# A change to a kernel

A Trainium2 kernel in raw Bass. Each change is traced through the code before it is run; then its result is given, and at the end why.

## The inputs

From the reference program:

~~~python
kernel_name = 'mk_early_fusion_d2_tok_img512_r4_e7622a'
~~~

The reference program's inputs, by name, type and shape:

~~~text
x: float32 [16, 3, 96, 96]
txt: float32 [16, 512, 128]
L0_tok_w: float32 [128, 768]
L0_tok_b: float32 [128]
L0_attn_W1: float32 [128, 640]
L0_attn_b1: float32 [640]
L0_attn_W2: float32 [256, 128]
L0_attn_b2: float32 [128]
L0_attn_gamma: float32 [2, 128]
L0_attn_beta: float32 [2, 128]
L0_attn_norm_scale: float32 []
L0_ffn_W_router: float32 [128, 32]
L0_ffn_b_router: float32 [32]
L0_ffn_W_up: float32 [8, 128, 341]
L0_ffn_b_up: float32 [8, 341]
L0_ffn_W_down: float32 [32, 341, 128]
L0_ffn_b_down: float32 [32, 128]
L1_attn_Wqkv: float32 [384, 128]
L1_attn_gamma: float32 [384]
L1_attn_beta: float32 [384]
L1_attn_Wproj: float32 [128, 128]
L1_attn_bproj: float32 [128]
L1_ffn_ln_scale: float32 [128]
L1_ffn_ln_bias: float32 [128]
L1_ffn_shared_in_w: float32 [512, 128]
L1_ffn_shared_out_w: float32 [128, 256]
L1_ffn_shared_out_b: float32 [128]
L1_ffn_expert_in_w: float32 [512, 128]
L1_ffn_expert_out_weight: float32 [8, 128, 256]
L1_ffn_expert_out_bias: float32 [8, 128]
L1_ffn_group_gate_w: float32 [2, 128]
L1_ffn_expert_gate_w: float32 [8, 128]
L1_ffn_group_bias: float32 [2]
L1_ffn_expert_bias: float32 [8]
~~~

## The kernel

This version passes the check below. Parts that the changes do not touch are left out, as marked.

~~~python
import concourse.bass as bass
from concourse import mybir
from contextlib import ExitStack
import numpy as np
F32 = mybir.dt.float32
BF16 = mybir.dt.bfloat16
I32 = mybir.dt.int32
F32R = mybir.dt.float32r
ALU = mybir.AluOpType
ACT = mybir.ActivationFunctionType
AX = mybir.AxisListType
B = 16
P = 128
TEXT = 512
PATCHES = 36
S = TEXT + PATCHES
NT = B * S
HALF = S // 2
ROPE = S // 2
# ... lines 20 to 24 left out
SEGP = -(-SEG // 32) * 32
# ... lines 26 to 37 left out
HEADS = 8
HD = 16
# ... lines 40 to 48 left out
    at = 0
# ... lines 50 to 64 left out
def layernorm(nc, k, H, XN, variants, tag, gain=None):
    sets = NGRP
    with ExitStack() as st:
        sb = lambda n, s, d: st.enter_context(nc.sbuf_tensor(f"{tag}_{n}", s, d))
# ... lines 69 to 91 left out
        def _(pe):
# ... lines 93 to 110 left out
            def broadcast(i, vg):
                v, g = divmod(vg, NGRP)
# ... lines 113 to 134 left out
        def _(act):
            act.wait_ge(eps_set, eps0 + nv)
            for i in range(sets):
                for n in range(8):
                    g, j = divmod(n, 2)
                    c = 8 * i + n
                    act.wait_ge(centred, centred0 + c + 1)
                    last = nc.scalar.activation(tokens(XN, i, g, j), xc_ps[c % 3][:, 0:HALF], ACT.Copy)
# ... lines 143 to 148 left out
                for v, (a, _) in enumerate(variants):
                    nc.scalar.activation(rstd[v][:], var_ps[:, 0:HALF], ACT.Sqrt, bias=eps[v][:], scale=a).then_inc(std_done, 1)
# ... lines 151 to 170 left out
        def _(dve):
# ... lines 172 to 186 left out
            def scale(i):
# ... lines 188 to 205 left out
            for t in range(1, sets + 1):
                if t < sets:
                    invert(t)
                scale(t - 1)
def load_inputs(nc, x, k, H):
    with ExitStack() as st:
        sem = lambda n: nc.alloc_semaphore(f"in_{n}")
# ... lines 213 to 220 left out
        half = B * PATCHES // 2
        Hb = H[:, 0:NT].rearrange("p (b s) -> p b s", b=B)
        block = st.enter_context(nc.Block())
        consts = [("center", "center"), ("mean_rows", "mean_rows"), ("pick_row", "pick_row"), ("cols", "cols"),
                  ("ident", "ident"), ("W1", "W1"), ("W2", "W2"), ("same_expert", "same_expert"),
                  ("earlier_group", "earlier_group"), ("router", "router"), ("group_row", "group_row"), ("lanes", "lanes")]
        @block.sync
        def _(sp):
# ... lines 229 to 236 left out
            for part in range(3):
                r = slice(32 * part, 32 * part + 1)
# ... lines 239 to 244 left out
        def _(act):
# ... lines 246 to 249 left out
            for j in range(2):
                act.wait_ge(embedded, j + 1)
                nc.scalar.activation(Hb[:, 8 * j:8 * j + 8, 0:PATCHES],
                                     emb[j][:, 0:half].rearrange("p (b s) -> p b s", b=8),
                                     ACT.Identity, bias=k["cols"][:, at:at + 1]).then_inc(evacuated, 1)
        @block.tensor
        def _(pe):
            pe.wait_ge(img_in, 32)
            for j in range(2):
                for t in range(TOK_K):
                    last = nc.tensor.matmul(emb[j][:, 0:half], tok_w[:, t, :], patches[:, t, j * half:(j + 1) * half],
# ... lines 261 to 278 left out
def gated_attention(nc, k, x, H, HN, moe_d):
    used = []
    with ExitStack() as st:
        sb = lambda n, s, d=F32: st.enter_context(nc.sbuf_tensor(f"ga_{n}", s, d))
        ps = lambda n, s: st.enter_context(nc.psum_tensor(f"ga_{n}", s, F32))
        sem = lambda n: used.append(nc.alloc_semaphore(f"ga_{n}")) or used[-1]
# ... lines 285 to 310 left out
        met, hs_low, qk_low, w_cut = sem("met"), sem("hs_low"), sem("qk_low"), sem("w_cut")
# ... lines 312 to 319 left out
        def half(t, b, j):
# ... lines 321 to 337 left out
        def _(pe):
            def project(p, col0):
                for j in range(2):
                    last = split_matmul(nc, misc[:, j, 0:HALF], [w[:, col0:col0 + P] for w in W1p],
                                        [part[:, j * HALF:(j + 1) * HALF] for part in hs[p]], True, True)
                return last
            def project_base(b, p):
                pe.wait_ge(hs_low, b + 1)
                project(p, 2 * EXPAND).then_inc(base_ps, 1)
            def project_u(b, p, e):
# ... lines 348 to 351 left out
                project(p, e * P).then_inc(u_ps, 1)
            def project_v(b, p, tails):
                if tails:
                    pe.wait_ge(v_sb, 2 * b + 1)
                    tiles = [(tail0, tail, 0, 0), (ROPE + tail0, tail, 0, 1)]
                else:
                    pe.wait_ge(u_sb, 2 * b + 2)
                    tiles = [(m0, P, t // 2, t % 2) for t, m0 in enumerate((0, P, ROPE, ROPE + P))]
                for m0, rows, bank, side in tiles:
# ... lines 361 to 372 left out
            def score(b, p, g, first=False):
                j, mt = divmod(g, 3)
# ... lines 375 to 379 left out
                for side in range(2):
                    m = slice(side * ROPE + m0, side * ROPE + m0 + rows)
# ... lines 382 to 384 left out
            def weigh(b, p, g, first=False):
                j, mt = divmod(g, 3)
# ... lines 387 to 439 left out
        def _(act):
# ... lines 441 to 461 left out
            def kernel_of(b, g, first=False):
                j, mt = divmod(g, 3)
# ... lines 464 to 505 left out
        def _(pool):
# ... lines 507 to 510 left out
            def make(b, p, n, first=False):
# ... lines 512 to 515 left out
                pool.sem_inc(met, 1)
                flat = base[:].rearrange("p a b -> p (a b)")
                for dst in ((q, q_parts[p][0]), (key, key_parts[p][0]))[n]:
                    last = nc.gpsimd.tensor_scalar(dst[:], flat, col("gamma", n), col("beta", n), ALU.mult, ALU.add)
# ... lines 520 to 556 left out
        def _(dve):
            def rotate(b, g, first=False):
                j, mt = divmod(g, 3)
# ... lines 560 to 617 left out
        sb = lambda n, s, d=F32: st.enter_context(nc.sbuf_tensor(n, s, d))
# ... lines 619 to 628 left out
def token_rows(nc, k, XN, L, rows_d):
    with ExitStack() as st:
        sb = lambda n, s, d=F32: st.enter_context(nc.sbuf_tensor(f"tr_{n}", s, d))
        ps = lambda n, s: st.enter_context(nc.psum_tensor(f"tr_ps_{n}", s, F32))
        sem = lambda n: st.enter_context(nc.semaphore(f"tr_s_{n}"))
# ... lines 634 to 637 left out
        kept, logits, logits_out, turned, copied = (
            sem(n) for n in ("kept", "logits", "logits_out", "turned", "copied"))
# ... lines 640 to 643 left out
        def _(act):
            act.sem_inc(logits_out, 1)
            at, _ = COLS["router_b"]
            with act.Fori(0, NGRP) as i:
                for g in range(NGRP):
                    act.wait_ge(turned, 4 * i + g + 1)
                    nc.scalar.activation(xs[g % 2][:], XN[:, bass.ds((g * NGRP + i) * S, S)], ACT.Copy).then_inc(kept, 1)
# ... lines 651 to 654 left out
        def _(pe):
            pe.sem_inc(turned, 2)
            with pe.Fori(0, NGRP) as i:
                for g in range(NGRP):
# ... lines 659 to 668 left out
                    for t in range(4):
                        nc.tensor.transpose(row_ps[g % 2][:, 0, t * P:(t + 1) * P], xs[g % 2][:, t * P:(t + 1) * P], k["ident"][:])
                    nc.tensor.transpose(row_ps[g % 2][0:tail, 1, 0:P], xs[g % 2][:, 4 * P:S], k["ident"][:]).then_inc(turned, 1)
        @block.vector
        def _(dve):
            dve.sem_inc(copied, 2)
            nc.vector.memset(L[:, SEG:SEGP], 0.0)
            with dve.Fori(0, NGRP) as i:
                for g in range(NGRP):
                    n = 4 * i + g
                    dve.wait_ge(turned, n + 3)
# ... lines 680 to 695 left out
def choose_tokens(nc, k, x, L, rows_d, slots_d, gather_idx, scatter_idx):
    with ExitStack() as st:
        sb = lambda n, s, d=F32: st.enter_context(nc.sbuf_tensor(f"ct_{n}", s, d))
        ps = lambda n, s: st.enter_context(nc.psum_tensor(f"ct_ps_{n}", s, F32))
        sem = lambda n: st.enter_context(nc.semaphore(f"ct_s_{n}"))
        NB32 = SEGP // 32
        T = sb("turned", [P, SEGP])
        PR = sb("probs", [P, SEGP])
        V = sb("order", [P, SEGP])
# ... lines 705 to 732 left out
        (step, exps, counted, summed, probs_out, desc_done, rounds_known, id_ready, id_sent, lists_in, lists_f,
         turned, extra, met, id_free) = (sem(n) for n in ("step", "exps", "counted", "summed", "probs_out", "desc_done", "rounds_known",
                                            "id_ready", "id_sent", "lists_in", "lists_f", "turned", "extra", "met", "id_free"))
# ... lines 736 to 754 left out
        def _(dve):
# ... lines 756 to 766 left out
            link(nc.vector.tensor_reduce(mx[:], T3, AX.X, ALU.max))
            link(nc.vector.tensor_tensor(T3, T3, mx[:].unsqueeze(2).broadcast_to([P, NB32, 32]), ALU.subtract))
            dve.wait_ge(exps, 1)
            link(nc.vector.tensor_reduce(sm[:], T3, AX.X, ALU.add))
# ... lines 771 to 784 left out
            link(nc.vector.tensor_single_scalar(V[:].bitcast(I32), PR[:].bitcast(I32), LOW, ALU.logical_shift_right))
            link(nc.vector.tensor_copy(keys[:], V[:].bitcast(I32)))
# ... lines 787 to 802 left out
            link(nc.vector.reduce_max(n_left_f[:], blk_ps[:], AX.X))
# ... lines 804 to 812 left out
            link(nc.vector.scalar_tensor_tensor(V[:], PR[:], thr, desc[:], ALU.is_ge, ALU.mult))
            nc.vector.tensor_scalar(mark[:], PR[:], thr, None, ALU.is_gt, ALU.add, accum_out=n_gt[:]).then_inc(counted, 1)
            dve.wait_ge(counted, N1 + 1)
            link(nc.vector.scalar_tensor_tensor(V[:], mark[:], 4096.0, V[:], ALU.mult, ALU.add))
# ... lines 817 to 827 left out
            link(nc.vector.reduce_max(n_round_f[:], blk_ps[:], AX.X))
# ... lines 829 to 835 left out
            with dve.Fori(0, steps) as i:
                for p in range(2):
                    at = s1 + (i * 2 + p) * 6
                    nc.vector.max(top[p][:], V[:]).then_inc(step, 1)
                    dve.wait_ge(step, at + 1)
                    nc.vector.tensor_single_scalar(ok[:], top[p][:], 4096.0, ALU.is_gt)
                    nc.vector.match_replace(V[:], top[p][:], V[:], -1.0).then_inc(step, 1)
# ... lines 843 to 861 left out
            dve.wait_ge(turned, 1)
# ... lines 863 to 869 left out
        def _(act):
            act.wait_ge(step, 3)
            nc.scalar.activation(T[:], T[:], ACT.Exp).then_inc(exps, 1)
            for i in range(EARLY):
# ... lines 874 to 876 left out
                nc.scalar.activation(junk[:], keys[:, ON_DVE:SEGP], ACT.Sign, bias=trial[:], scale=-1.0, accum_out=signs[:]).then_inc(by_act, 1)
        @block.tensor
        def _(pe):
# ... lines 880 to 889 left out
            nc.tensor.matmul(blk_ps[:], open_[:], k["ident"][:], start=True, stop=True).then_inc(summed, 1)
# ... lines 891 to 899 left out
            nc.tensor.matmul(blk_ps[:], n_blk[:], k["ident"][:], start=True, stop=True).then_inc(summed, 1)
            pe.wait_ge(lists_f, 1)
            for o, tiles in enumerate(PAIR_TILES):
                for t, (p0, s0, n) in enumerate(tiles):
                    last = nc.tensor.matmul(idx_ps[p0:p0 + n, 2 * o + t, :], lst[:, s0:s0 + n], k["ident"][0:NE, 0:NE], start=True, stop=True)
            last.then_inc(turned, 1)
        @block.sync
        def _(sp):
# ... lines 908 to 910 left out
            for g in range(NGRP):
                q0 = slice(32 * g, 32 * g + 32)
# ... lines 913 to 920 left out
        def _(pool):
# ... lines 922 to 924 left out
            with pool.Fori(0, steps) as i:
                for p in range(2):
                    pool.wait_ge(id_ready, 2 * i + p + 1)
                    pool.sem_inc(met, 1)
# ... lines 929 to 934 left out
def run_experts(nc, k, x, gather_idx, scatter_idx, rows_d, y_d):
    with ExitStack() as st:
        sb = lambda n, s, d=F32: st.enter_context(nc.sbuf_tensor(f"ex_{n}", s, d))
        ps = lambda n, s: st.enter_context(nc.psum_tensor(f"ex_ps_{n}", s, F32))
        sem = lambda n: st.enter_context(nc.semaphore(f"ex_s_{n}"))
# ... lines 940 to 953 left out
        turned, xt_out, up_done, hid_done, y_done, y_out, y_free, met_act = (
            sem(n) for n in ("turned", "xt_out", "up_done", "hid_done", "y_done", "y_out", "y_free", "met_act"))
# ... lines 956 to 994 left out
        def _(pe):
            def turn(q, r, o, nth):
# ... lines 997 to 1001 left out
                for n, t in enumerate(range(3) if o == 0 else range(3, PTILES)):
                    last = nc.tensor.transpose(xt_ps[o][:, n * P:(n + 1) * P], rows[r][:, t, 0:P], k["ident"][:])
                last.then_inc(turned, 1)
# ... lines 1005 to 1038 left out
        def _(act):
# ... lines 1040 to 1042 left out
            with act.Fori(0, PAIRS // STEP) as i:
                for m in range(STEP):
                    q = i * STEP + m
                    for o in range(2):
                        e = 2 * q + o
                        act.wait_ge(turned, e + 1)
                        act.wait_ge(up_done, 6 * q - 6 + 24)
                        if o == 0:
                            nc.scalar.activation(xt[m % 2][:, 0:LEAD], xt_ps[0][:, 0:LEAD], ACT.Copy).then_inc(xt_out, 1)
                        else:
                            nc.scalar.activation(xt[m % 2][:, LEAD:PTILES * P], xt_ps[1][:, 0:PTILES * P - LEAD], ACT.Copy).then_inc(xt_out, 1)
# ... lines 1054 to 1071 left out
def add_rows(nc, k, H, y_d):
    with ExitStack() as st:
        sem = lambda n: st.enter_context(nc.semaphore(f"ar_{n}"))
        NBUF = 4
        rows = [[st.enter_context(nc.sbuf_tensor(f"ar_rows{p}{q}", [P, 5, P], F32)) for q in range(2)] for p in range(NBUF)]
        out_ps = [st.enter_context(nc.psum_tensor(f"ar_ps{p}", [P, 2, 512], F32)) for p in range(NBUF)]
        turned, summed, joined = sem("turned"), sem("summed"), sem("joined")
# ... lines 1079 to 1082 left out
        def _(sp):
            sp.sem_inc(turned, NBUF)
            with sp.Fori(0, B // NBUF) as i:
                for p in range(NBUF):
                    c = NBUF * i + p
                    sp.wait_ge(turned, c + 1)
# ... lines 1089 to 1093 left out
        def _(pool):
            with pool.Fori(0, B // NBUF) as i:
                for p in range(NBUF):
                    pool.wait_ge(loaded[p], 64 * i + 64)
                    for n, t in ((P, slice(0, 4)), (tail, slice(4, 5))):
# ... lines 1099 to 1101 left out
        def _(pe):
            pe.sem_inc(summed, NBUF)
            with pe.Fori(0, B // NBUF) as i:
                for p in range(NBUF):
# ... lines 1106 to 1108 left out
                    for t in range(4):
                        nc.tensor.transpose(out_ps[p][:, 0, t * P:(t + 1) * P], rows[p][0][:, t, :], k["ident"][:])
                    nc.tensor.transpose(out_ps[p][:, 1, 0:tail], rows[p][0][0:tail, 4, :], k["ident"][0:tail, 0:tail]).then_inc(turned, 1)
        @block.vector
        def _(dve):
            with dve.Fori(0, B // NBUF) as i:
                for p in range(NBUF):
                    c = NBUF * i + p
                    dve.wait_ge(turned, NBUF + c + 1)
                    for at, n, bank in ((0, 4 * P, 0), (4 * P, tail, 1)):
                        hb = H[:, bass.ds(c * S + at, n)]
                        last = nc.vector.tensor_tensor(hb, hb, out_ps[p][:, bank, 0:n], ALU.add)
                    last.then_inc(summed, 1)
MAGIC = float(1 << 23)
UPWARD = 1.0 + 2.0 ** -23
def spiking_attention(nc, k, x, H):
    with ExitStack() as st:
        sb = lambda n, s, d=F32: st.enter_context(nc.sbuf_tensor(f"sa_{n}", s, d))
        QKV = sb("qkv", [P, 3, NT])
        scale = sb("scale", [P, 3])
        shift = sb("shift", [P, 3])
        with ExitStack() as lnst:
            XN = lnst.enter_context(nc.sbuf_tensor("XN3", [P, NT], F32))
            layernorm(nc, k, H, XN, [(1.0, 1e-5)], "ln3")
            project_qkv(nc, k, x, XN, QKV, scale, shift)
        attend(nc, k, x, H, QKV, scale, shift)
def project_qkv(nc, k, x, XN, QKV, scale, shift):
    with ExitStack() as st:
        sb = lambda n, s, d=F32: st.enter_context(nc.sbuf_tensor(f"pq_{n}", s, d))
        sem = lambda n: st.enter_context(nc.semaphore(f"pq_s_{n}"))
# ... lines 1139 to 1147 left out
        w_in, cut, clipped, spiked, projected, kept, counted, met, stats_done, std_done = (
            sem(n) for n in ("w_in", "cut", "clipped", "spiked", "projected", "kept", "counted", "met", "stats", "std"))
# ... lines 1150 to 1170 left out
        def _(act):
            act.sem_inc(kept, NQ)
            with act.Fori(0, B // NQ) as i:
                for m in range(NQ):
                    for t in range(3):
                        n = 3 * (NQ * i + m) + t
                        act.wait_ge(projected, n + 2)
                        act.sem_inc(met, 1)
                        nc.scalar.activation(QKV[:, t, bass.ds((NQ * i + m) * S, S)].rearrange("p (a b) -> p a b", a=2),
                                             q_ps[(3 * m + t) % NQ][:, :, 0:HALF], ACT.Copy).then_inc(kept, 1)
            act.wait_ge(stats_done, 1)
            nc.scalar.activation(tmp[:], mv[:, :, 1], ACT.Sqrt, bias=eps[:], scale=1.0).then_inc(std_done, 1)
        @block.vector
        def _(dve):
            dve.wait_ge(w_in, 16)
            for part in range(3):
                nc.vector.tensor_copy(w3[:, part, :], w[:]).then_inc(cut, 1)
                dve.wait_ge(cut, 2 * part + 1)
                nc.vector.tensor_tensor(w[:], w[:], w3[:, part, :], ALU.subtract).then_inc(cut, 1)
                dve.wait_ge(cut, 2 * part + 2)
            nc.vector.memset(eps[:], 1e-5).then_inc(cut, 1)
            def spike(c, p):
                xb = XN[:, bass.ds(c * S, S)]
                nc.vector.tensor_scalar(xb, xb, 4.0, 0.0, ALU.min, ALU.max).then_inc(clipped, 1)
                dve.wait_ge(clipped, c + 1)
                dve.wait_ge(projected, 3 * c - 2)
                dve.sem_inc(met, 1)
                nc.vector.tensor_scalar(xb, xb, UPWARD, MAGIC, ALU.mult, ALU.add).then_inc(spiked, 1)
                dve.wait_ge(spiked, 2 * c + 1)
                nc.vector.tensor_scalar(spikes[p][:], xb, MAGIC, None, ALU.subtract).then_inc(spiked, 1)
            def count(c, m):
                for t in range(3):
                    n = 3 * c + t
                    dve.wait_ge(kept, NQ + n + 1)
                    dve.sem_inc(met, 1)
                    for j in range(2):
                        last = nc.vector.bn_stats(stats[:, t, bass.ds(2 * c + j, 1), :].rearrange("p a b -> p (a b)"),
                                                  QKV[:, t, bass.ds(c * S + j * HALF, HALF)])
                    last.then_inc(counted, 1)
            def first_spike(c, p):
                xb = XN[:, c * S:(c + 1) * S]
                nc.vector.tensor_scalar(xb, xb, 4.0, 0.0, ALU.min, ALU.max).then_inc(clipped, 1)
                dve.wait_ge(clipped, c + 1)
                nc.vector.tensor_scalar(xb, xb, UPWARD, MAGIC, ALU.mult, ALU.add).then_inc(spiked, 1)
                dve.wait_ge(spiked, 2 * c + 1)
                nc.vector.tensor_scalar(spikes[p][:], xb, MAGIC, None, ALU.subtract).then_inc(spiked, 1)
            first_spike(0, 0)
            with dve.Fori(0, B // NQ - 1) as i:
                for m in range(NQ):
                    spike(NQ * i + m + 1, (m + 1) % 2)
                    count(NQ * i + m, m)
            for m in range(NQ):
                c = B - NQ + m
                if c + 1 < B:
                    spike(c + 1, (m + 1) % 2)
                count(c, m)
            dve.wait_ge(counted, 3 * B)
            for t in range(3):
                last = nc.vector.bn_aggr(mv[:, t, :], stats[:, t].rearrange("p a b -> p (a b)"))
            last.then_inc(stats_done, 1)
            dve.wait_ge(std_done, 1)
            g0, b0 = COLS["bn_gamma"][0], COLS["bn_beta"][0]
            nc.vector.reciprocal(tmp[:], tmp[:]).then_inc(cut, 1)
            dve.wait_ge(cut, 8)
            nc.vector.tensor_tensor(scale[:], tmp[:], k["cols"][:, g0:g0 + 3], ALU.mult).then_inc(cut, 1)
            dve.wait_ge(cut, 9)
            nc.vector.tensor_tensor(tmp[:], mv[:, :, 0], scale[:], ALU.mult).then_inc(cut, 1)
            dve.wait_ge(cut, 10)
            nc.vector.tensor_tensor(shift[:], k["cols"][:, b0:b0 + 3], tmp[:], ALU.subtract).then_inc(cut, 1)
def attend(nc, k, x, H, QKV, scale, shift):
    with ExitStack() as st:
        sb = lambda n, s, d=F32: st.enter_context(nc.sbuf_tensor(f"at_{n}", s, d))
        sem = lambda n: st.enter_context(nc.semaphore(f"at_s_{n}"))
# ... lines 1244 to 1257 stand in the diff
        ident = sb("ident", [P, P], BF16)
        out_r = [sb(f"out_r{j}", [P, QA + j * QR]) for j in range(2)]
        out_s = [sb(f"out_s{j}", [P, QA + j * QR], BF16) for j in range(2)]
        w = out_r[1][:, 0:P]
        w3 = sb("w3", [P, 3, P], BF16)
        headmask = sb("headmask", [P, HEADS])
        four = sb("four", [P, 1])
        up_scale = sb("up_scale", [P, 3])
        up_shift = sb("up_shift", [P, 3])
        slot = [st.enter_context(nc.psum_tensor(f"at_slot{n}", [P, 2, 512], F32)) for n in range(3)]
        out_ps = [st.enter_context(nc.psum_tensor(f"at_out{j}", [P, 512], F32)) for j in range(2)]
        (w_in, cut, q_rect, k_rect, v_rect, q_lift, k_lift, v_lift, q_spiked, q_ready, k_ready, v_ready, sum_ready, s_ps, by_dve, by_act,
         o_done, vt_ps, v_pos, v_neg, out_relu, out_lift, out_spiked, proj_ps, resid, ready, met, met_act, met_pe) = (sem(n) for n in (
            "w_in", "cut", "q_rect", "k_rect", "v_rect", "q_lift", "k_lift", "v_lift", "q_spiked", "q_ready", "k_ready", "v_ready", "sum_ready",
            "scores", "by_dve", "by_act", "o_done", "vt", "v_pos", "v_neg", "out_relu", "out_lift", "out_spiked", "proj", "resid", "ready",
            "met", "met_act", "met_pe"))
# ... lines 1274 to 1285 stand in the diff
                for m in range(3):
                    body(3 * i + m + 1, (m + 1) % 3, False, False)
            for b in range(B - 3, B):
                body(b, b % 3, False, b == B - 1)
        @block.sync
        def _(sp):
            sp.dma_start(w, x["wproj"]).then_inc(w_in, 16)
            sp.dma_start(headmask[:], x["headmask"]).then_inc(w_in, 16)
        @block.tensor
        def _(pe):
            def score(b, m, T, half, first=False):
                n = STEPS * b + T
                if half == 0 and T == 0:
                    pe.wait_ge(q_ready, b + 1)
                    pe.wait_ge(k_ready, b + 1)
                if not first:
                    if half == 0:
# ... lines 1303 to 1315 stand in the diff
                                                    ks[m][:, t * P:t * P + rows_of(t)], qm[m][:, 2 * g:2 * g + 2, 2 * QA:S], start=True, stop=True)
                last.then_inc(s_ps, 1)
            def weigh(b, m, T):
                n = STEPS * b + T
                if T == 0:
# ... lines 1321 to 1359 stand in the diff
                        score(*ahead(b, m, T, 1), 1)
# ... lines 1361 to 1374 stand in the diff
            batches(pe, steps_of)
            project(B - 1, 1)
        @block.scalar
        def _(act):
            def clip_high(b, m, T, first=False):
                n = STEPS * b + T
# ... lines 1381 to 1398 stand in the diff
                act.wait_ge(o_done, STEPS * b + (KT if j == 0 else STEPS))
                act.wait_ge(sum_ready, b + 1)
                if not (isinstance(b, int) and b == 0):
                    act.wait_ge(out_spiked, 2 * b + j - 1)
                act.sem_inc(met_act, 1)
                nc.scalar.activation(out_r[j][:], out_ps[j][:, 0:width(j)], ACT.Relu, bias=vsum[m][:], scale=float(HD) ** -0.5).then_inc(out_relu, 1)
            def steps_of(b, m, first, final):
                for T in range(STEPS):
                    clip_high(b, m, T, first)
                    if T == 0 and not first:
                        out_rectify(b - 1, (m + 2) % 3, 1)
                    if T == 2 and not (isinstance(b, int) and b + 2 >= B):
                        rectify(b + 2, Q, q_rect)
                    if T == 3 and not (isinstance(b, int) and b + 2 >= B):
# ... lines 1413 to 1421 stand in the diff
                rectify(b, Q, q_rect)
                rectify(b, K, k_rect)
                rectify(b, V, v_rect)
            negative_values(0, 0)
            batches(act, steps_of)
            out_rectify(B - 1, (B - 1) % 3, 1)
        def lift(eng, dst, of, by):
            return eng.tensor_scalar(dst, of, by, MAGIC, ALU.mult, ALU.add)
        def settle(eng, dst, of):
            return eng.tensor_scalar(dst, of, MAGIC + 4.0, MAGIC, ALU.min, ALU.subtract)
        def mask(eng, m, h):
            return eng.tensor_scalar(qm[m][:, h, :], qs[:], headmask[:, h:h + 1], 1.0, ALU.mult, ALU.mult)
        @block.gpsimd
        def _(pool):
            def lift_queries(b):
                pool.wait_ge(q_rect, b + 1)
                lift(nc.gpsimd, raw(Q, b), raw(Q, b), 1.0).then_inc(q_lift, 1)
            def keys(b):
                pool.wait_ge(k_rect, b + 1)
                lift(nc.gpsimd, raw(K, b), raw(K, b), 1.0).then_inc(k_lift, 1)
                pool.wait_ge(k_lift, b + 1)
                if b > 2:
                    pool.wait_ge(s_ps, 2 * STEPS * (b - 2))
                settle(nc.gpsimd, ks[b % 3][:], raw(K, b)).then_inc(k_ready, 1)
            def values(b):
                pool.wait_ge(v_rect, b + 1)
                lift(nc.gpsimd, raw(V, b), raw(V, b), 1.0).then_inc(v_lift, 1)
                pool.wait_ge(v_lift, b + 1)
# ... lines 1450 to 1456 stand in the diff
                    if b > 2:
                        pool.wait_ge(s_ps, 2 * STEPS * (b - 2))
                for h in heads:
# ... lines 1460 to 1468 stand in the diff
            values(0)
            lift_queries(1)
            keys(1)
            pool.wait_ge(q_ready, 1)
            masks(1, range(HEADS))
# ... lines 1474 to 1489 stand in the diff
                n = STEPS * b + T
# ... lines 1491 to 1514 stand in the diff
                    dve.wait_ge(q_ready, b)
# ... lines 1516 to 1521 stand in the diff
                dve.sem_inc(met, 1)
                settle(nc.vector, out_s[j][:], out_r[j][:]).then_inc(out_spiked, 1)
            def residual(b, j):
                dve.wait_ge(proj_ps, 2 * b + j + 1)
                hb = H[:, bass.ds(b * S + j * QA, width(j))]
                at, _ = COLS["proj_b"]
                dve.sem_inc(met, 1)
                nc.vector.scalar_tensor_tensor(hb, out_ps[j][:, 0:width(j)], k["cols"][:, at:at + 1], hb, ALU.add, ALU.add).then_inc(resid, 1)
# ... lines 1530 to 1548 stand in the diff
                nc.vector.memset(vv[m][:], 0.0)
                nc.vector.memset(vsum[m][:], 0.0)
                nc.vector.memset(slot[m][:], 0.0)
            for j in range(2):
                nc.vector.memset(out_ps[j][:], 0.0)
            nc.vector.tensor_scalar(up_scale[:], scale[:], UPWARD, None, ALU.mult)
            nc.vector.tensor_scalar(up_shift[:], shift[:], UPWARD, None, ALU.mult).then_inc(ready, 1)
            nc.vector.tensor_copy(ident[:], k["ident"][:])
            dve.wait_ge(w_in, 32)
            dve.wait_ge(ready, 1)
            settle_queries(0)
            dve.wait_ge(q_spiked, 1)
            for h in range(HEADS):
                last = mask(nc.vector, 0, h)
            last.then_inc(q_ready, 1)
            settle_queries(1)
            for part in range(3):
                nc.vector.tensor_copy(w3[:, part, :], w).then_inc(cut, 1)
                dve.wait_ge(cut, 2 * part + 1)
                nc.vector.tensor_tensor(w, w, w3[:, part, :], ALU.subtract).then_inc(cut, 1)
                dve.wait_ge(cut, 2 * part + 2)
            dve.sem_inc(ready, 1)
            sum_values(0, 0)
            positive_values(0, 0)
            batches(dve, steps_of)
            settle_out(B - 1, 1)
            residual(B - 1, 1)
def last_ffn(nc, k, x, H, out):
    with ExitStack() as st:
        sb = lambda n, s, d=F32: st.enter_context(nc.sbuf_tensor(f"ff_{n}", s, d))
        F = sb("tokens", [P, NTP])
        layernorm(nc, k, H, F, [(1.0 + 1e-5, 1e-10)], "ln4")
        comb = sb("comb", [P, TILES, NEX])
        cnt = sb("cnt", [P, TILES, NEX + 1])
        shapes = {"expert_in": [P, 4 * P], "shared_in": [P, 4 * P], "expert_out": [P, 2, NEX * P], "shared_out": [P, 2, P],
                  "out_bias": [NEX + 1, P]}
        high = {n: sb(f"{n}_high", s, F32R) for n, s in shapes.items()}
        low = {n: sb(f"{n}_low", s, F32R) for n, s in shapes.items()}
        route_tokens(nc, k, x, F, comb, cnt, high, low)
        mix_experts(nc, k, H, F, comb, cnt, high, low, out)
def route_tokens(nc, k, x, F, comb, cnt, high, low):
    with ExitStack() as st:
        sb = lambda n, s, d=F32: st.enter_context(nc.sbuf_tensor(f"rt_{n}", s, d))
        sem = lambda n: st.enter_context(nc.semaphore(f"rt_s_{n}"))
        gates = sb("gates", [P, 10])
        weights = {n: sb(n, list(t.shape)) for n, t in high.items()}
        NB = 4
        fb = [sb(f"chunk{p}", [P, CH]) for p in range(NB)]
        GL = sb("logits", [P, TILES, 10])
        s, ns, mx, tot = (sb(n, [P, TILES]) for n in ("second", "first", "max", "total"))
        es, tmp, pr, sel = (sb(n, [P, TILES, 4]) for n in ("chosen", "tmp", "probs", "sel"))
        beats = sb("beats", [P, TILES, 6])
        gl_ps = [st.enter_context(nc.psum_tensor(f"rt_ps{p}", [P, 512], F32)) for p in range(NB)]
        gates_in, scaled, kept, gated, copied, step, shifted, exps, met, loaded, w_high, w_low = (
            sem(n) for n in ("gates_in", "scaled", "kept", "gated", "copied", "step", "shifted", "exps", "met", "loaded",
                             "w_high", "w_low"))
        GLW = CT * 10
# ... lines 1606 to 1624 left out
        def _(act):
            def keep(c, p):
                act.wait_ge(gated, c + 1)
                act.sem_inc(met, 1)
                nc.scalar.activation(fb[p][:], F[:, bass.ds(c * CH, CH)], ACT.Copy).then_inc(kept, 1)
# ... lines 1630 to 1646 left out
        def _(dve):
# ... lines 1648 to 1671 left out
            link(nc.vector.tensor_reduce(mx[:], es[:], AX.X, ALU.max))
            nc.vector.tensor_tensor(es[:], es[:], wide(mx, 4), ALU.subtract).then_inc(shifted, 1)
            dve.wait_ge(exps, 1)
            link(nc.vector.tensor_reduce(tot[:], es[:], AX.X, ALU.add))
# ... lines 1676 to 1695 left out
            link(nc.vector.tensor_reduce(tot[:], pr[:], AX.X, ALU.add))
# ... lines 1697 to 1704 left out
def mix_experts(nc, k, H, F, comb, cnt, high, low, out):
    with ExitStack() as st:
        sb = lambda n, s, d=F32: st.enter_context(nc.sbuf_tensor(f"mx_{n}", s, d))
        sem = lambda n: st.enter_context(nc.semaphore(f"mx_s_{n}"))
# ... lines 1709 to 1721 left out
        high_done, low_done, f_high, f_low, stored, met = (sem(n) for n in ("high", "low", "f_high", "f_low", "stored", "met"))
# ... lines 1723 to 1727 left out
        def ahead(c):
            return not isinstance(c, int) or c + 2 < CHUNKS
# ... lines 1730 to 1737 left out
        def _(sp):
            with sp.Fori(0, CHUNKS - 1) as c:
                sp.wait_ge(added, 2 * c + 3)
                sp.sem_inc(met, 1)
# ... lines 1742 to 1746 left out
        def _(pe):
            def project(c, p, s):
                if s == "E":
                    pe.wait_ge(hidden, 2 * c)
                else:
                    pe.wait_ge(hidden, 2 * c + 1)
                pe.wait_ge(f_low, c + 1)
                name = "expert_in" if s == "E" else "shared_in"
                for ps, at in ((a_ps, 0), (b_ps, 2)):
                    for f in range(2):
                        cols = slice((at + f) * P, (at + f + 1) * P)
                        last = split_matmul(nc, ps[:, f, 0:CH], (high[name][:, cols], low[name][:, cols]),
                                            (f_parts[p][0][:], f_parts[p][1][:]), True, True)
                last.then_inc(projected, 1)
            def experts(c, p, t):
                if t == 0:
                    pe.wait_ge(low_done, 2 * c + 1)
                tokens = slice(t * P, (t + 1) * P)
                for a in range(2):
                    pe.wait_ge(weighed, 6 * c + 2 * t + a + 1)
                    for f in range(2):
                        cols = slice(a * 512, (a + 1) * 512)
# ... lines 1769 to 1771 left out
            def turn_cnt(c):
                pe.wait_ge(cnt_kept, c + 1)
                pe.wait_ge(added, 2 * c + 1)
                for t in range(CT):
                    last = nc.tensor.transpose(r_ps[0:NEX + 1, t * P:(t + 1) * P], cnt_b[:, t, :], k["ident"][:])
                last.then_inc(cnt_ps, 1)
            def finish(c, p):
# ... lines 1779 to 1787 left out
                for t in range(CT):
                    last = nc.tensor.transpose(r_ps[:, t * P:(t + 1) * P], R[p][t][:], k["ident"][:])
                last.then_inc(y_done, 1)
            def body(c, p, first, final):
# ... lines 1792 to 1794 left out
                if not final:
                    project(c + 1, 1 - p, "E")
                experts(c, p, 1)
                turn_cnt(c)
                if not final:
                    project(c + 1, 1 - p, "S")
                experts(c, p, 2)
            pe.sem_inc(cnt_ps, 1)
            project(0, 0, "E")
            project(0, 0, "S")
# ... lines 1805 to 1807 left out
        def _(act):
# ... lines 1809 to 1811 left out
            def body(c, p, first, final):
# ... lines 1813 to 1815 left out
                nc.scalar.activation(cnt_t[:], r_ps[0:NEX + 1, 0:CH], ACT.Copy).then_inc(cnt_out, 1)
# ... lines 1817 to 1846 left out
        def _(dve):
            def f_high_part(c, p):
                if not (isinstance(c, int) and c < 2):
                    dve.wait_ge(projected, 2 * c - 2)
                nc.vector.tensor_copy(f_parts[p][0][:], F[:, bass.ds(c * CH, CH)]).then_inc(f_high, 1)
            def hide(c, p, s):
                dve.wait_ge(silu_done, 2 * c + 1 + (s == "S"))
                if not (isinstance(c, int) and c == 0):
# ... lines 1855 to 1858 left out
            def weigh(c, p, t):
# ... lines 1860 to 1866 left out
                nc.vector.tensor_reduce(R[p][t][:], weighted[:].rearrange("p e d -> p d e"), AX.X, ALU.add).then_inc(reduced, 1)
# ... lines 1868 to 1894 left out
def build(nc, x, out):
    with ExitStack() as ctx:
        sb = lambda n, s, d=F32: ctx.enter_context(nc.sbuf_tensor(n, s, d))
        H = sb("H", [P, NTP])
        k = {"center": sb("center_sb", [P, P]), "mean_rows": sb("mean_rows_sb", [P, 2, 32]), "pick_row": sb("pick_row_sb", [P, 2, P]),
             "pick_row_r": sb("pick_row_r", [P, 2, P], F32R),
             "cols": sb("cols_sb", [P, NCOLS]), "ident": sb("ident_sb", [P, P]), "W1": sb("W1_sb", [P, 5 * P]),
# ... lines 1902 to 1918 left out
def _arrays(inp):
# ... lines 1920 to 1961 left out
    a["ident"] = np.eye(P, dtype=f)
# ... lines 1963 to 1968 left out
    a["headmask"] = (lane[:, None] // HD == np.arange(HEADS)[None]).astype(f)
# ... lines 1970 to 1989 left out
~~~

## The check

Each version is built for the chip and then run in the instruction-level simulator with its race detector on. The run must end, and the outputs must be finite and agree with the reference within bounds. A version can fail by a data race, a semaphore race, a deadlock, NaN or inf, wrong values, a read of memory that it has not written, or a refusal by the build. The simulator fills memory that was never written with NaN and refuses most reads of bytes that still belong to an earlier tile.

## Change 1, to the kernel above

~~~diff
--- before.py
+++ after.py
@@ -1244,14 +1244,17 @@
         QA = 256
         QR = S - 2 * QA
         KT = 5
-        STEPS = 2 * KT + 1
+        STEPS = 2 * KT
         TAIL = S - 4 * P
+        AGAIN = 64
+        TWICE = AGAIN + TAIL
+        LAST = STEPS - 1
         qs = sb("qs", [P, S], BF16)
-        vs = sb("vs", [P, S], BF16)
+        vs = sb("vs", [P, 4 * P + TWICE], BF16)
         vsum = [sb(f"vsum{m}", [P, 1]) for m in range(3)]
         ks = [sb(f"ks{m}", [P, S], BF16) for m in range(3)]
         qm = [sb(f"qm{m}", [P, HEADS, S], BF16) for m in range(3)]
-        vv = [sb(f"vv{m}", [P, KT, 2, 4, 32], BF16) for m in range(3)]
+        vv = [sb(f"vv{m}", [P, KT, 2 * P], BF16) for m in range(3)]
         spare = k["down_b3"][:, 0:8 * QA].rearrange("p (h g n) -> p h g n", h=2, g=2)
         clip = [[sb(f"clip{n}{half}", [P, 2, 2 * QA], BF16) for half in range(2)] for n in range(2)]
         clip.append([spare[:, half] for half in range(2)])
@@ -1274,12 +1277,24 @@
         Q, K, V = range(3)
         rows_of = lambda t: P if t < 4 else TAIL
         width = lambda j: QA + j * QR
-        vt_view = out_ps[0][:, 0:KT * P // 2].bitcast(BF16).rearrange("p (t g d) -> p t g d", t=KT, g=4)
+        full_keys = out_ps[0][:, QA:QA + 2 * P].bitcast(BF16)
+        tail_keys = out_ps[1][:, width(1):width(1) + P // 2].bitcast(BF16)
         block = st.enter_context(nc.Block())
         def raw(c, b):
             return QKV[:, c, bass.ds(b * S, S)]
         def ahead(b, m, T, by):
             return (b, m, T + by) if T + by < STEPS else (b + 1, (m + 1) % 3, T + by - STEPS)
+        def parts_of(T):
+            if T == 4:
+                return [(0, 4, 0, TAIL), (1, 4, AGAIN, TAIL)]
+            return [(0, T, 0, P)] if T < 4 else [(1, T - 5, 0, P)]
+        def weights_of(m, t, e, g, r0, r):
+            return vv[m][r0:r0 + r, t, 112 * e + 32 * g:112 * e + 32 * g + 32]
+        def values_to(m, tiles, heads):
+            at = vv[m][:, tiles, :].rearrange("p t (e g d) -> p t e g d", e=2, g=4)
+            return at[:, :, :, heads, 0:HD]
+        def values_from(flat, tiles, heads):
+            return flat.rearrange("p (t g e d) -> p t e g d", t=tiles, g=4, e=2)[:, :, :, heads, :]
         def batches(eng, body):
             body(0, 0, True, False)
             with eng.Fori(0, 4) as i:
@@ -1303,13 +1318,13 @@
                         pe.wait_ge(by_act, n - 1)
                     else:
                         pe.wait_ge(by_dve, n)
-                to = slot[(m + 2 * T + half) % 3]
+                to = slot[(2 * m + 2 * T + half) % 3]
                 pe.sem_inc(met_pe, 1)
                 for g in (2 * half, 2 * half + 1):
-                    if T < 2 * KT:
-                        j, t = divmod(T, KT)
-                        last = nc.tensor.matmul(to[0:rows_of(t), g % 2, :].rearrange("p (s n) -> p s n", s=2), ks[m][:, t * P:t * P + rows_of(t)],
-                                                qm[m][:, 2 * g:2 * g + 2, j * QA:(j + 1) * QA], start=True, stop=True)
+                    if T < LAST:
+                        for j, t, r0, r in parts_of(T):
+                            last = nc.tensor.matmul(to[r0:r0 + r, g % 2, :].rearrange("p (s n) -> p s n", s=2), ks[m][:, t * P:t * P + r],
+                                                    qm[m][:, 2 * g:2 * g + 2, j * QA:(j + 1) * QA], start=True, stop=True)
                     else:
                         for t in range(KT):
                             last = nc.tensor.matmul(to[0:rows_of(t), g % 2, 2 * QR * t:2 * QR * (t + 1)].rearrange("p (s n) -> p s n", s=2),
@@ -1321,39 +1336,37 @@
                     pe.wait_ge(v_neg, b + 1)
                     if not (isinstance(b, int) and b == 0):
                         pe.wait_ge(resid, 2 * b - 1)
-                if T == KT:
+                if T == 4:
                     pe.wait_ge(resid, 2 * b)
                 pe.wait_ge(by_dve, n + 1)
                 pe.wait_ge(by_act, n + 1)
                 pe.sem_inc(met_pe, 1)
-                for t in [T % KT] if T < 2 * KT else range(KT):
-                    r = rows_of(t)
+                from_ = clip[(m + T) % 3]
+                for j, t, r0, r in parts_of(T) if T < LAST else [(1, t, 0, rows_of(t)) for t in range(KT)]:
                     for e in range(2):
                         for g in range(4):
-                            if T < 2 * KT:
-                                to = out_ps[T // KT][32 * g:32 * g + 32, 0:QA]
-                                of = clip[(2 * m + T) % 3][g // 2][0:r, g % 2, e * QA:(e + 1) * QA]
+                            if T < LAST:
+                                to = out_ps[j][32 * g:32 * g + 32, 0:QA]
+                                of = from_[g // 2][r0:r0 + r, g % 2, e * QA:(e + 1) * QA]
+                                opens, closes = T == 4 * j and e == 0, T == (4, LAST - 1)[j] and e == 1
                             else:
                                 to = out_ps[1][32 * g:32 * g + 32, QA:QA + QR]
-                                of = clip[(2 * m + T) % 3][g // 2][0:r, g % 2, 2 * QR * t + e * QR:2 * QR * t + (e + 1) * QR]
-                            last = nc.tensor.matmul(to, vv[m][0:r, t, e, g, :], of, start=T in (0, KT) and e == 0,
-                                                    stop=e == 1 and (T == KT - 1 or (T == 2 * KT and t == KT - 1)), skip_group_check=True)
+                                of = from_[g // 2][0:r, g % 2, 2 * QR * t + e * QR:2 * QR * t + (e + 1) * QR]
+                                opens, closes = t == 0 and e == 0, t == KT - 1 and e == 1
+                            last = nc.tensor.matmul(to, weights_of(m, t, e, g, r0, r), of, start=opens, stop=closes, skip_group_check=True)
                 last.then_inc(o_done, 1)
-            def project(b, j, final=False):
+            def project(b, j):
                 pe.wait_ge(out_spiked, 2 * b + j + 1)
-                if j == 0 and not final:
-                    pe.wait_ge(v_neg, b + 2)
                 for part in range(3):
                     last = nc.tensor.matmul(out_ps[j][:, 0:width(j)], w3[:, part, :], out_s[j][:], start=part == 0, stop=part == 2)
                 last.then_inc(proj_ps, 1)
-            def turn_values(b, first=False):
+            def turn_values(b):
                 pe.wait_ge(v_ready, b + 1)
-                if not first:
-                    pe.wait_ge(out_relu, 2 * b - 1)
-                flat = out_ps[0][:, 0:KT * P // 2].bitcast(BF16)
-                for t in range(KT):
-                    last = nc.tensor.transpose(flat[0:rows_of(t), t * P:(t + 1) * P], vs[:, t * P:t * P + rows_of(t)], ident[:])
-                last.then_inc(vt_ps, 1)
+                if not (isinstance(b, int) and b == 0):
+                    pe.wait_ge(v_neg, b)
+                for t in range(4):
+                    nc.tensor.transpose(full_keys[:, t * P:(t + 1) * P], vs[:, t * P:(t + 1) * P], ident[:])
+                nc.tensor.transpose(tail_keys[0:TWICE, :], vs[:, 4 * P:4 * P + TWICE], ident[:]).then_inc(vt_ps, 1)
             def steps_of(b, m, first, final):
                 for T in range(STEPS):
                     if T + 1 < STEPS or not final:
@@ -1361,14 +1374,14 @@
                     if T + 2 < STEPS or not final:
                         score(*ahead(b, m, T, 2), 0)
                     weigh(b, m, T)
-                    if T == 3 and not first:
+                    if T == 2 and not first:
                         project(b - 1, 1)
-                    if T == 7 and not final:
+                    if T == 3 and not final:
                         turn_values(b + 1)
-                    if T == 9:
-                        project(b, 0, final)
+                    if T == 7:
+                        project(b, 0)
             pe.wait_ge(ready, 2)
-            turn_values(0, True)
+            turn_values(0)
             score(0, 0, 0, 0, True)
             score(0, 0, 0, 1, True)
             score(0, 0, 1, 0, True)
@@ -1381,18 +1394,20 @@
                 act.wait_ge(s_ps, 2 * n + 2)
                 if not (first and T < 3):
                     act.wait_ge(o_done, n - 2)
-                of, to = slot[(m + 2 * T + 1) % 3], clip[(2 * m + T) % 3][1]
+                of, to = slot[(2 * m + 2 * T + 1) % 3], clip[(m + T) % 3][1]
                 act.sem_inc(met_act, 1)
-                if T < 2 * KT:
-                    r = rows_of(T % KT)
+                if T < LAST:
+                    r = TWICE if T == 4 else P
                     nc.scalar.activation(to[0:r], of[0:r], ACT.Relu, bias=four[0:r], scale=-1.0).then_inc(by_act, 1)
                 else:
                     nc.scalar.activation(to[:, :, 0:2 * QR * KT], of[:, :, 0:2 * QR * KT], ACT.Relu, bias=four[:], scale=-1.0).then_inc(by_act, 1)
             def negative_values(b, m):
                 act.wait_ge(v_pos, b + 1)
+                heads = slice(2, 4)
                 for e in range(2):
-                    last = nc.scalar.activation(vv[m][:, :, e, 2:4, HD * e:HD * e + HD], vt_view[:, :, 2:4, HD * e:HD * e + HD], ACT.Copy, scale=-1.0)
-                last.then_inc(v_neg, 1)
+                    nc.scalar.activation(values_to(m, slice(0, 4), heads)[:, :, e], values_from(full_keys, 4, heads)[:, :, e], ACT.Copy, scale=-1.0)
+                nc.scalar.activation(values_to(m, slice(4, 5), heads)[0:TWICE, 0], values_from(tail_keys, 1, heads)[0:TWICE, 0], ACT.Copy,
+                                     scale=-1.0).then_inc(v_neg, 1)
             def rectify(b, c, done):
                 nc.scalar.activation(raw(c, b), raw(c, b), ACT.Relu, bias=up_shift[:, c:c + 1], scale=up_scale[:, c:c + 1]).then_inc(done, 1)
             def out_rectify(b, m, j):
@@ -1413,9 +1428,9 @@
                         rectify(b + 2, K, k_rect)
                     if T == 5:
                         out_rectify(b, m, 0)
-                    if T == 7 and not final:
+                    if T == 6 and not final:
                         negative_values(b + 1, (m + 1) % 3)
-                    if T == 8 and not (isinstance(b, int) and b + 2 >= B):
+                    if T == 7 and not (isinstance(b, int) and b + 2 >= B):
                         rectify(b + 2, V, v_rect)
             act.wait_ge(ready, 1)
             for b in range(2):
@@ -1450,7 +1465,8 @@
                 if b > 0:
                     pool.wait_ge(vt_ps, b)
                     pool.wait_ge(sum_ready, b)
-                settle(nc.gpsimd, vs[:], raw(V, b)).then_inc(v_ready, 1)
+                settle(nc.gpsimd, vs[:, 0:S], raw(V, b))
+                settle(nc.gpsimd, vs[:, 4 * P + AGAIN:4 * P + TWICE], raw(V, b)[:, 4 * P:S]).then_inc(v_ready, 1)
             def masks(b, heads):
                 if heads[0] == 0:
                     pool.wait_ge(q_spiked, b + 1)
@@ -1460,9 +1476,7 @@
                     last = mask(nc.gpsimd, b % 3, h)
                 if heads[-1] == HEADS - 1:
                     last.then_inc(q_ready, 1)
-            def lift_out(b, j):
-                pool.wait_ge(out_relu, 2 * b + j + 1)
-                lift(nc.gpsimd, out_r[j][:], out_r[j][:], UPWARD).then_inc(out_lift, 1)
+            nc.gpsimd.memset(vs[:, S:4 * P + AGAIN], 0.0)
             pool.wait_ge(w_in, 32)
             lift_queries(0)
             keys(0)
@@ -1474,16 +1488,10 @@
             for b in range(B):
                 if b + 1 < B:
                     values(b + 1)
-                if b > 0:
-                    lift_out(b - 1, 1)
                 if b + 2 < B:
                     lift_queries(b + 2)
                     keys(b + 2)
-                    masks(b + 2, range(0, 4))
-                lift_out(b, 0)
-                if b + 2 < B:
-                    masks(b + 2, range(4, HEADS))
-            lift_out(B - 1, 1)
+                    masks(b + 2, range(HEADS))
         @block.vector
         def _(dve):
             def clip_low(b, m, T, first=False):
@@ -1491,24 +1499,25 @@
                 dve.wait_ge(s_ps, 2 * n + 1)
                 if not (first and T < 3):
                     dve.wait_ge(o_done, n - 2)
-                of, to = slot[(m + 2 * T) % 3], clip[(2 * m + T) % 3][0]
+                of, to = slot[(2 * m + 2 * T) % 3], clip[(m + T) % 3][0]
                 dve.sem_inc(met, 1)
-                if T < 2 * KT:
-                    r = rows_of(T % KT)
+                if T < LAST:
+                    r = TWICE if T == 4 else P
                     nc.vector.tensor_scalar(to[0:r], of[0:r], 4.0, None, ALU.min).then_inc(by_dve, 1)
                 else:
                     nc.vector.tensor_scalar(to[:, :, 0:2 * QR * KT], of[:, :, 0:2 * QR * KT], 4.0, None, ALU.min).then_inc(by_dve, 1)
             def positive_values(b, m):
                 dve.wait_ge(vt_ps, b + 1)
+                heads = slice(0, 2)
                 for e in range(2):
-                    last = nc.vector.tensor_copy(vv[m][:, :, e, 0:2, HD * e:HD * e + HD], vt_view[:, :, 0:2, HD * e:HD * e + HD])
-                last.then_inc(v_pos, 1)
+                    nc.vector.tensor_copy(values_to(m, slice(0, 4), heads)[:, :, e], values_from(full_keys, 4, heads)[:, :, e])
+                nc.vector.tensor_copy(values_to(m, slice(4, 5), heads)[0:TWICE, 0], values_from(tail_keys, 1, heads)[0:TWICE, 0]).then_inc(v_pos, 1)
             def sum_values(b, m):
                 dve.wait_ge(v_ready, b + 1)
                 if not (isinstance(b, int) and b < 3):
                     dve.wait_ge(out_relu, 2 * b - 3)
                 dve.sem_inc(met, 1)
-                nc.vector.tensor_reduce(vsum[m][64:P, :], vs[64:P, :], AX.X, ALU.add).then_inc(sum_ready, 1)
+                nc.vector.tensor_reduce(vsum[m][64:P, :], vs[64:P, 0:S], AX.X, ALU.add).then_inc(sum_ready, 1)
             def settle_queries(b):
                 dve.wait_ge(q_lift, b + 1)
                 if not (isinstance(b, int) and b == 0):
@@ -1516,6 +1525,9 @@
                 dve.sem_inc(met, 1)
                 settle(nc.vector, qs[:], raw(Q, b)).then_inc(q_spiked, 1)
             def settle_out(b, j):
+                dve.wait_ge(out_relu, 2 * b + j + 1)
+                dve.sem_inc(met, 1)
+                lift(nc.vector, out_r[j][:], out_r[j][:], UPWARD).then_inc(out_lift, 1)
                 dve.wait_ge(out_lift, 2 * b + j + 1)
                 if not (isinstance(b, int) and b == 0):
                     dve.wait_ge(proj_ps, 2 * b + j - 1)
@@ -1530,19 +1542,19 @@
             def steps_of(b, m, first, final):
                 for T in range(STEPS):
                     clip_low(b, m, T, first)
-                    if T == 2 and not first:
+                    if T == 1 and not first:
                         settle_out(b - 1, 1)
-                    if T == 4 and not first:
+                    if T == 3 and not first:
                         residual(b - 1, 1)
+                    if T == 4 and not final:
+                        positive_values(b + 1, (m + 1) % 3)
                     if T == 5 and not (isinstance(b, int) and b + 2 >= B):
                         settle_queries(b + 2)
-                    if T == 6 and not final:
+                    if T == 6:
+                        settle_out(b, 0)
+                    if T == 7 and not final:
                         sum_values(b + 1, (m + 1) % 3)
-                    if T == 7 and not final:
-                        positive_values(b + 1, (m + 1) % 3)
                     if T == 8:
-                        settle_out(b, 0)
-                    if T == 10:
                         residual(b, 0)
             nc.vector.memset(four[:], 4.0)
             for m in range(3):
~~~

### Trace

1. Hunks in order.
   - Constants: `STEPS` 11→10, `AGAIN`=64, `TWICE`=100, `LAST`=9. `vs` widens to 612 columns and `vv` becomes [P,5,256].
   - Views: `vt_view` is replaced by `full_keys` (columns 256:512 of `out_ps[0]`) and `tail_keys` (columns 292:356 of `out_ps[1]`). Helpers `parts_of`, `weights_of`, `values_to` and `values_from` are new.
   - `score`: slot index is 2m+2T+half, and T=4 does both tails.
   - `weigh`: clip index is m+T, with new start/stop flags. The `resid` wait moves to T=4.
   - `project`: the `v_neg` wait is gone. `turn_values` waits `v_neg` instead of `out_relu`.
   - PE places: project(b-1,1) at T=2, turn_values(b+1) at T=3, project(b,0) at T=7.
   - ACT: clip rows change, `negative_values` moves to T=6, and V rectify moves to T=7.
   - Pool: second settle into `vs`, a memset of the gap, and `lift_out` removed.
   - DVE: clip rows, `positive_values` at T=4, lift inside `settle_out`, and other places moved.

2. Rotation. A batch makes 20 halves and 20 mod 3 = 2, matching `2 * m`. It makes 10 clips and 10 mod 3 = 1, matching `m + T`. Across m=2→0 the slot index goes 4+20=24≡0, and the next batch starts at 0. These agree on PE, ACT and DVE.

3. Step coverage. T=0..3 does j=0, t=0..3. T=4 does (0,4,rows 0:36) and (1,4,rows 64:100). T=5..8 does j=1, t=0..3, and T=9 does the last 36 queries. Every pair is covered. Clips read rows 0:100, where rows 36:63 hold the memset or older finite scores, and `weigh` does not read them.

4. Weights layout. Values for e=0 lie at 32g..32g+15, and for e=1 at 128+32g..+15. `weights_of` with e=1 starts at 112+32g: sixteen zero columns, then the values. The zeros come from `memset(vv[m][:], 0.0)`. Rows 64:100 of tile 4 come from `vs` columns 576:612, written by the second settle; columns 548:576 come from the Pool memset. All bytes have a writer.

5. Out lift. `lift_out` moved from Pool to DVE with the same `out_relu` and `out_lift` counts: 2b+j+1. DVE at T=6 waits ACT's T=5 `out_rectify`, which waits `o_done` 10b+5, given by weigh(4). PE's project at T=7 waits `out_spiked` from DVE's T=6. PE has already issued scores for steps 7 and 8 by then, so there is no cycle.

6. Is there a cycle around turn_values(b+1) at T=3? It waits `v_ready` b+2 and `v_neg` b+1. Pool's values(b+1) needs `vt_ps` b+1 and `sum_ready` b+1, both given in the previous batch or the preamble. None is seen.

7. PSUM sharing: which accumulations are open when the transposes run? For b=0, weigh(0) starts `out_ps[0][.,0:256]` with `T == 4 * j and e == 0`. weigh(1), (2) and (3) add. Then turn_values(1) writes `full_keys`, columns 256:512 of that same 2 KiB bank, on all 128 partitions. Then weigh(4) has part j=0 with `opens` False, since T==0 is required. The Trainium skill's PSUM page says a 2-byte PE transpose clears the bank's bits as `first_mm` does, whatever its flag. On that rule the j=0 matmul at T=4, e=0 finds clear bits and overwrites the sum of tiles 0..3. Output queries 0..255 would keep only the tail keys. Formerly the transposes ran at T=7, when group 0 was closed and group 1 stood in the other bank.

8. Is the bank also shared between engines in time? PE at T=3 ends with `vt_ps` reaching b+2. DVE at T=4 runs clip_low, incrementing `by_dve` to n+1, then `positive_values(b + 1, ...)` reading `full_keys` in `out_ps[0]` and `tail_keys` in `out_ps[1]`. PE at T=4 issues its scores, then weigh(4), which waits `resid` 2b, `by_dve` n+1 and `by_act` n+1. For b=0, n=4: `by_dve` ≥ 5 is given by clip_low before the copy starts. `by_act` ≥ 5 comes from ACT's own clip, independent of `v_pos`. Nothing makes weigh(4) wait for `v_pos`. Its matmuls write columns 0:256 of `out_ps[0]` and `out_ps[1]` on all four quadrants while DVE reads the same banks.

9. Could another wait in `score` close it? score(6,0) at T=4 and score(5,1) wait on clip counts of earlier steps only. The increment of `by_dve` for step 5 does follow the copies on DVE, so it closes the hazard for weigh(5), but not for weigh(4). The pair is unordered. The same PSUM page says a TensorE write with a VectorE read on one bank and quadrant raises a collision even at disjoint columns.

10. The ACT side. `negative_values` at T=6 waits `v_pos` b+2 and comes after clip_high(6) has incremented `by_act`. weigh(6) writes `out_ps[1]` columns 0:256 and can run while ACT reads `tail_keys` in `out_ps[1]`. Again nothing orders them. Also, ACT's out_rectify(b,0) at T=5 reads `out_ps[0]` and waits only `o_done` and `sum_ready`. DVE's positive_values has no count that it waits for, although weigh(4) completing delays it somewhat.

11. Did the old ordering protect this? The old `project(b, 0)` waited `v_neg` b+2 before writing the bank of the transposed values, and steps T=5..10 touched only `out_ps[1]`. That bank separation is gone. The byte ranges stay disjoint: 256:512 against 0:256, and 292:356 against 0:256 and 256:292. A detector working by bytes would be silent here, and only step 7 would then bite.

12. Weighing. Two faults stand: an unordered bank share between PE and DVE (also PE and ACT), met from batch 0, step 4, and cleared written bits that make sums wrong. The first is met during the run, before outputs are compared. The forecast is a data race in the form of a PSUM bank conflict, with wrong values as the next most likely.

Verdict before the run: it fails with a data race (chance of passing: 17 in 100).

### Result

The version failed with a data race.

~~~text
PsumBankConflict: PSUM bank conflict (core 0): PE WRITE(at_out0) and the earlier DVE READ(at_out0) both use PSUM bank 6, partitions 0-31, and nothing orders them: the earlier instruction is DVE instruction #1080 and engine PE is only synchronized with DVE instructions through #1078.
Prior Instruction I-10329 : DVE TensorCopy out=[dt.bfloat16@at_vv1_set+128:[[1280, 128], [256, 4], [32, 2], [1, 16]]] in=[dt.bfloat16@at_out0_set+528:[[1024, 128], [128, 4], [32, 2], [1, 16]]] 
Current Instruction I-7311 :  PE Matmult out=[dt.float32@at_out0_set:[[512, 32], [1, 256]]] in=[dt.bfloat16@at_clip10_set:[[1024, 36], [1, 256]], dt.bfloat16@at_vv0_set+1024:[[1280, 36], [1, 32]]] start_tensor_calc=False stop_tensor_calc=False tile_size=(64, 32) tile_position=(0, 0) 
~~~

## Trying a fix

Step 8 found it: bank 6 is `at_out0`, the DVE read is a copy of `positive_values(1, 1)`, and the PE write is `weigh(4)`, with `tile_size=(64, 32)`. Steps 7 and 10 name the same misplaced transposes, so both transposed views need bank 6 between group closure and `project(b, 0)`.

~~~diff
--- before.py
+++ after.py
@@ -1279,5 +1279,5 @@
         width = lambda j: QA + j * QR
         full_keys = out_ps[0][:, QA:QA + 2 * P].bitcast(BF16)
-        tail_keys = out_ps[1][:, width(1):width(1) + P // 2].bitcast(BF16)
+        tail_keys = out_ps[0][:, 0:P // 2].bitcast(BF16)
         block = st.enter_context(nc.Block())
         def raw(c, b):
@@ -1356,6 +1356,8 @@
                             last = nc.tensor.matmul(to, weights_of(m, t, e, g, r0, r), of, start=opens, stop=closes, skip_group_check=True)
                 last.then_inc(o_done, 1)
-            def project(b, j):
+            def project(b, j, final=False):
                 pe.wait_ge(out_spiked, 2 * b + j + 1)
+                if j == 0 and not final:
+                    pe.wait_ge(v_neg, b + 2)
                 for part in range(3):
                     last = nc.tensor.matmul(out_ps[j][:, 0:width(j)], w3[:, part, :], out_s[j][:], start=part == 0, stop=part == 2)
@@ -1364,5 +1366,5 @@
                 pe.wait_ge(v_ready, b + 1)
                 if not (isinstance(b, int) and b == 0):
-                    pe.wait_ge(v_neg, b)
+                    pe.wait_ge(out_relu, 2 * b - 1)
                 for t in range(4):
                     nc.tensor.transpose(full_keys[:, t * P:(t + 1) * P], vs[:, t * P:(t + 1) * P], ident[:])
@@ -1377,8 +1379,8 @@
                     if T == 2 and not first:
                         project(b - 1, 1)
-                    if T == 3 and not final:
+                    if T == 6 and not final:
                         turn_values(b + 1)
                     if T == 7:
-                        project(b, 0)
+                        project(b, 0, final)
             pe.wait_ge(ready, 2)
             turn_values(0)
@@ -1547,5 +1549,5 @@
                     if T == 3 and not first:
                         residual(b - 1, 1)
-                    if T == 4 and not final:
+                    if T == 6 and not final:
                         positive_values(b + 1, (m + 1) % 3)
                     if T == 5 and not (isinstance(b, int) and b + 2 >= B):
~~~

Group 0 closes at T=4; `out_relu` frees bank 6 before the T=6 transposes, and `v_neg` holds `project(b, 0)` until both engines have copied. Steps 5 to 9 write only bank 7, so no open group loses its bits. The added T=6 waits follow that step's clips on DVE and ACT, and no cycle appears. The last batch skips `v_neg`. The never-run row-64 tail matmuls remain the main risk. Chance of passing: 86 in 100.

The patched version passed the check.

The run confirms that the patched order passes; the version was not run on a chip. The patch cures the bank share and should cure the bit clearing, which no run tested alone. It gives up the change's transposes at T=3 beside the j=0 sum. The forecast's "Steps 5 to 9 write only bank 7" is false: it holds for `weigh`, but in those steps PE's `turn_values` and `project(b, 0, final)` write `out_ps[0]`. Its "never-run row-64 tail matmuls" fits `weigh` only: `score` had issued its own into rows 64:100 before the reported `weigh(4)`.

## Why change 1 failed

The deciding rule, in the message and on the Trainium skill's PSUM page, goes by bank and quadrant, not bytes. That page measures error and wrong reads for a TensorE write against a VectorE read even at disjoint columns, so on a chip the read can return wrong data when the two overlap in time. Before the change, `v_neg` in `project(b, 0, final)` stood behind both readers, and `weigh` stayed out of their bank meanwhile.

The trace in hindsight. The trace's forecast was right. Step 8 decided it: "Nothing makes weigh(4) wait for `v_pos`". Step 10 has one phrase that is false for b > 0: out_rectify(b,0) "waits only `o_done` and `sum_ready`", where it also waits `out_spiked` 2b-1; for batch 0 the phrase holds. Step 11's "steps T=5..10 touched only `out_ps[1]`" is true of `weigh` but not of the whole steps: the old `turn_values` at T=7 and `project(b, 0, final)` at T=9 wrote `out_ps[0]`. Step 11's doubt about a detector working by bytes is settled: the check works by bank. Step 7's second fault, transposes clearing the written bits of the open j=0 group, follows from the skill's PSUM page but was not shown by a run. The patched version lacks it, since both views are transposed into `out_ps[0]` at T=6, after that group closed at T=4. Step 10's ACT read of `tail_keys` beside `weigh` at T=6 was likewise not shown, and is gone there.

To carry over. When a reschedule places transposed data in spare columns of a PSUM bank that still accumulates, check by whole bank and quadrant that the next matmul there is ordered after the readers, by their own counts or by a later count that implies they are done, and that no accumulation group is open there when the transpose clears the bits.
